# A change to a kernel

A Trainium2 kernel in raw Bass. Each change is traced through the code before it is run; then its result is given, and at the end why.

## The inputs

From the reference program:

~~~python
kernel_name = 'mk_xattn_ffn_d1_seqx_r4_1aa149'
~~~

The reference program's inputs, by name, type and shape:

~~~text
x: float32 [16, 100, 512]
ctx_2048: float32 [16, 361, 512]
mask_BxS2_bk0: bool [16, 361]
L0_xattn_norm_w: float32 [512]
L0_xattn_wq: float32 [512, 512]
L0_xattn_wk: float32 [512, 512]
L0_xattn_wv: float32 [512, 512]
L0_xattn_wo: float32 [512, 512]
L0_xattn_wg: float32 [512, 512]
L0_ffn_in_gamma: float32 [512]
L0_ffn_in_beta: float32 [512]
L0_ffn_agg_w: float32 [512, 512]
L0_ffn_agg_b: float32 [512]
L0_ffn_pn_gamma: float32 [512]
L0_ffn_pn_beta: float32 [512]
L0_ffn_d1_w: float32 [512, 2048]
L0_ffn_d1_b: float32 [2048]
L0_ffn_d2_w: float32 [2048, 512]
L0_ffn_d2_b: float32 [512]
L0_ffn_bc_w: float32 [512, 512]
L0_ffn_bc_b: float32 [512]
L0_ffn_gate_w: float32 [512, 512]
L0_ffn_gate_b: float32 [512]
L0_ffn_out_gamma: float32 [512]
L0_ffn_out_beta: float32 [512]
~~~

## The kernel

This version passes the check below. Parts that the changes do not touch are left out, as marked.

~~~python
from contextlib import ExitStack
import concourse.bass as bass
from concourse import mybir
F32 = mybir.dt.float32
F32R = mybir.dt.float32r
BF16 = mybir.dt.bfloat16
I32 = mybir.dt.int32
ALU = mybir.AluOpType
ACT = mybir.ActivationFunctionType
AX_X = mybir.AxisListType.X
B, L, D, M = 16, 100, 512, 361
NH, HD = 16, 32
P = 128
KD = D // P
GB = 4
NG = B // GB
GL = GB * L
F = 2048
FJ = F // D
FS = F // P
STEPS = 4
TAIL = M // 4
HEAD_ROWS = M - TAIL
SCALE = float(HD) ** -0.5
EPS_LN, EPS_IN = 1e-5, 1e-6
# ... lines 26 to 33 left out
        self.units = 8
        self.lots = GB if full else 1
        self.group_units = self.units * self.lots
        self.lot_keys = self.keys * (1 if full else GB)
        self.chunks = [(c, min(P, self.keys - c)) for c in range(0, self.keys, P)]
        self.v_tiles = len(self.chunks) if full else GB
# ... lines 40 to 46 left out
def xattn_ffn(nc, a):
    ctx = ExitStack()
    with ctx:
        def sb(name, shape, dt=F32):
            return ctx.enter_context(nc.sbuf_tensor(name, shape, dt))
        def sem(name):
            return ctx.enter_context(nc.semaphore(name))
        def parts_at(names, at):
            out = []
            for name, n in names:
                out.append(nc.alloc_sbuf_tensor_at(name, [P, KD, n], F32R, offset=at, align_bytes=32))
                at += KD * n * 4
            return out
        x = sb("x", [L, B, D])
        at_w = nc.sbuf_base
# ... lines 62 to 71 left out
        c_arena = sb("c_arena", [P, 2888])
# ... lines 73 to 84 left out
        ident = sb("ident", [P, P])
        pick = sb("pick", [P, B])
        ones = sb("ones", [1, B])
# ... lines 88 to 101 left out
        rstd1 = sb("rstd1", [L, B])
# ... lines 103 to 115 left out
        agg, bc = (o_arena[:, i * KD * D:(i + 1) * KD * D].rearrange("p (k n) -> p k n", k=KD) for i in range(2))
        wq_h, wq_l, wg_h, wg_l = parts_at([("wq_h", D), ("wq_l", D), ("wg_h", D), ("wg_l", D)], at_w)
# ... lines 118 to 123 stand in the diff
                 "wo": (stage, wo_h, wo_l, False), "fg": (stage, fg_h, fg_l, False)}
        d1 = w_arena[:, :].rearrange("p (k n) -> p k n", k=KD)
# ... lines 126 to 128 left out
        d2 = kv_arena[:, :].rearrange("p (k n) -> p k n", k=FS)
# ... lines 130 to 134 left out
        probs = [c_arena[0:L, KD * M + i * UNIT:KD * M + (i + 1) * UNIT] for i in range(2)]
        hid = parts = c_arena[:, 0:D]
        z_t = c_arena[:, D:D + FS * B]
        thought = c_arena[0:B, 800:800 + D]
# ... lines 139 to 145 stand in the diff
        norm_w, in_gamma, in_beta, gate_b, bc_b = (vecs[:, i, :] for i in range(5))
        pn_gamma, pn_beta = (pn_vecs[:, i, :] for i in range(2))
        ps_s = ctx.enter_context(nc.psum_tensor("ps_s", [P, 2, 512], F32))
        ps_pt = ctx.enter_context(nc.psum_tensor("ps_pt", [P, 2, 512], F32))
# ... lines 150 to 155 stand in the diff
        w_loaded = {n: sem(f"{n}_loaded") for n in ("wq", "wk", "wg", "wv", "wo", "fg", "agg", "bc", "d1", "d2")}
        last_row_loaded, bias_row_loaded = sem("last_row_loaded"), sem("bias_row_loaded")
        stored = [sem(f"stored{s}") for s in range(GB)]
        warmed = sem("warmed")
        filled, zeroed, hid_zeroed, bias_made, picks_made, flag_step, flag_set, half_made = (
            sem(n) for n in ("filled", "zeroed", "hid_zeroed", "bias_made", "picks_made", "flag_step", "flag_set",
                             "half_made"))
        high_made = {n: sem(f"{n}_high_made") for n in ("wq", "wg", "wo", "fg")}
        low_made = {n: sem(f"{n}_low_made") for n in ("wq", "wg", "wo", "fg")}
        st_made, mv_made, var_ready, rstd_ready, norm_ready = (
            sem(n) for n in ("st_made", "mv_made", "var_ready", "rstd_ready", "norm_ready"))
        xt_done, xt_high, xt_kept, back1_done = (sem(n) for n in ("xt_done", "xt_high", "xt_kept", "back1_done"))
        done = {k: sem(f"{k}_done") for k in ("q", "k", "v", "g", "o", "fg")}
        kept = {k: sem(f"{k}_kept") for k in ("q", "k", "v", "g", "o", "fg")}
        scored, maxed, shifted, raised, summed, inverted, weighted, divided, turned, turn_kept, mixed_v, mix_high, mix_kept = (
            sem(n) for n in ("scored", "maxed", "shifted", "raised", "summed", "inverted", "weighted", "divided",
                             "turned", "turn_kept", "mixed_v", "mix_high", "mix_kept"))
        x1_ready, st1_made, mv1_made, mean1_ready, var1_ready, rstd1_ready = (
            sem(n) for n in ("x1_ready", "st1_made", "mv1_made", "mean1_ready", "var1_ready", "rstd1_ready"))
        norm2_ready, tr2_done, tr2_high, tr2_used = (
# ... lines 176 to 186 stand in the diff
             "o_eps_added", "o_rstd_ready", "o_scaled", "x_biased", "out_ready"))
        tail, full = Geometry(False), Geometry(True)
# ... lines 189 to 198 stand in the diff
            if geo.full:
                r = slice(64 * (u % 2), 64 * (u % 2) + 64)
                return att[r, u // 2, b * L:(b + 1) * L], ps_pv[r, 0:L]
            t = 2 * (u % 2)
            return att[:, t:t + 2, b * L:(b + 1) * L], ps_pv[:, 0:2 * L].rearrange("p (k n) -> p k n", k=2)
# ... lines 204 to 208 left out
        def is_first(g):
            return isinstance(g, int) and g == 0
# ... lines 211 to 218 left out
        passed = {n: sem(f"{n}_passed") for n in ("pe", "act", "dve", "pool")}
        def wait_apart(name, eng, signal, value):
            eng.wait_ge(signal, value)
            eng.sem_inc(passed[name], 1)
# ... lines 223 to 231 left out
        def _(sp):
# ... lines 233 to 235 left out
            def load_w(name, dst):
                sp.dma_start(dst, a[name]).then_inc(w_loaded[name], 16)
            def load_ctx(geo, i):
                src = a["ctx_full"] if geo.full else a["ctx_tail"]
                sp.dma_start(ctx_t[:, 0:KD * geo.lot_keys],
                             src[bass.ds(i, 1)].rearrange("a p n -> p (a n)")).then_inc(ctx_loaded, 16)
            def load_mask_row(geo):
                src = a["mask_row_full"] if geo.full else a["mask_row_tail"]
                sp.dma_start(mask_row[:, 0:NG * geo.keys], src).then_inc(mask_row_loaded, 16)
            def load_rest():
# ... lines 246 to 248 left out
                for dst, name in ((pick, "pick"), (pn_vecs, "pn_vecs"), (d1b, "d1b")):
                    sp.dma_start(dst[:], a[name]).then_inc(row_loaded, 16)
                for dst, name in ((gamma_row, "out_gamma"), (beta_row, "out_beta")):
                    sp.dma_start(dst[:, :], a[name].to_broadcast([L, D])).then_inc(row_loaded, 16)
                sp.wait_ge(low_made["wg"], KD)
                load_w("wo", stage[:, :, :])
            sp.dma_start(mask_any[:, :], a["mask"][:, 0:HEAD_ROWS]).then_inc(mask_loaded, 16)
            load_w("wk", wk)
            def attend(geo):
                load_ctx(geo, 0)
                load_x(0, GB, x_first_loaded)
                sp.dma_start(ident[:, :], a["ident"]).then_inc(const_loaded, 16)
                sp.dma_start(vecs[:, :, :], a["vecs"]).then_inc(const_loaded, 16)
                load_w("wq", wq_raw)
                load_mask_row(geo)
                load_rest()
                with sp.Fori(1, NG * geo.lots) as i:
                    sp.wait_ge(done["v"], geo.v_tiles * i)
# ... lines 267 to 277 stand in the diff
            for dst, name in ((agg_b, "agg_b"), (d2_b, "d2_b")):
# ... lines 279 to 285 stand in the diff
                    sp.wait_ge(out_ready, GB * g + s + 1)
                    sp.dma_start(a["out"][bass.ds(GB * g + s, 1)].rearrange("b l d -> l (b d)"),
                                 final[:, s, :]).then_inc(stored[s], 16)
            for s in range(GB):
                sp.wait_ge(stored[s], 16 * NG)
        @block.tensor
        def _(pe):
            mm_uses = []
# ... lines 294 to 297 left out
            def project(kind, count, rows, cols, mats, need=()):
                use = len(mm_uses)
                bank = ps_mm[use % 2]
                if use >= 2:
                    kind2, count2 = mm_uses[use - 2]
                    pe.wait_ge(kept[kind2], count2)
# ... lines 304 to 307 left out
                mm.then_inc(done[kind], 1)
                mm_uses.append((kind, count))
            def turn_x(n, b, after=None):
                if b:
                    pe.wait_ge(xt_kept, GB * n + b)
                elif after is not None:
                    pe.wait_ge(x1_ready, GB * after + GB)
# ... lines 315 to 341 left out
            def scores(geo, g, lot, u):
# ... lines 343 to 351 left out
                for k in range(2):
# ... lines 353 to 356 left out
                    bias = mask_bias[:, bass.ds(g * geo.keys, geo.keys)]
                    if geo.bank_heads > 1:
                        bias = bias.unsqueeze(1).to_broadcast([GB, geo.bank_heads, geo.keys])
# ... lines 360 to 375 left out
            def mix_values(geo, g, lot, u):
# ... lines 377 to 381 left out
                pe.wait_ge(kept["v"], geo.v_tiles * i + (geo.v_tiles if geo.full else geo.batch(lot, u) + 1))
# ... lines 383 to 392 left out
                mm.then_inc(mixed_v, 1)
            def turn_back(g, b, bank=ps_tr):
                if b and bank is ps_tr:
                    pe.wait_ge(x1_ready, GB * g + b)
                pe.wait_ge(kept["o"], KD * g + KD)
# ... lines 398 to 407 stand in the diff
                for k in range(KD):
                    t = pe.transpose(x2_bank(s, b)[:, k * L:(k + 1) * L], normed[:, b % 2, k * P:(k + 1) * P],
                                     ident[0:L, 0:L])
                t.then_inc(tr2_done, 1)
            def gate(s, m):
                project("fg", KD * s + m + 1, P, GL, in_parts(fg_h, fg_l, *x2_parts(s), m),
                        [(low_made["fg"], KD), (tr2_used, GB * s + GB)])
            def tail_part():
# ... lines 416 to 423 left out
                def body(g, last):
                    mm_uses[:] = [("q", KD - 1), ("q", KD)] if is_first(g) else [("o", KD * g - 1), ("o", KD * g)]
                    for u in range(tail.units):
# ... lines 427 to 429 left out
                        if u < GB:
                            project_v(tail, g, u)
                            if not is_first(g):
                                turn_back(g - 1, u)
                        else:
# ... lines 435 to 440 stand in the diff
                        project_k(tail, n, 0)
                        turn_x(n, 1)
# ... lines 443 to 449 left out
                        project_k(tail, n, 3)
                        mix_values(tail, g, 0, 7)
# ... lines 452 to 476 stand in the diff
            def full_part():
                pe.wait_ge(bias_made, 1)
                pe.wait_ge(picks_made, 1)
                with pe.Fori(0, NG) as g:
# ... lines 481 to 500 left out
                    pe.wait_ge(mix_kept, full.group_units * g + full.group_units)
                    for m in range(KD):
                        project_o(g, m)
                    for b in range(GB):
# ... lines 505 to 512 stand in the diff
            pe.wait_ge(filled, 3)
            def turn_thought(i):
# ... lines 515 to 518 left out
            def think(s, n, half):
# ... lines 520 to 536 left out
                pe.wait_ge(hid_ready, s + 1)
                for i in range(KD):
                    for j in range(FJ):
                        mm = pe.matmul(ps_s[32 * j:32 * j + 32, 1, :], hid_t[:, KD * i + j, :], d2[:, KD * j + i, :],
                                       start=(i == 0), stop=(i == KD - 1))
                mm.then_inc(down_done, 1)
# ... lines 543 to 558 stand in the diff
            pe.wait_ge(bias_row_loaded, 32)
# ... lines 560 to 575 stand in the diff
            pe.wait_ge(w_loaded["bc"], 16)
            pe.wait_ge(tht_ready, STEPS + 2)
# ... lines 578 to 580 left out
            pe.wait_ge(up_kept, STEPS + 1)
            for m in range(KD):
                mm = pe.matmul(ps_pv[:, m * B:(m + 1) * B], hid[:, m * P:(m + 1) * P], pick[:, :], start=True,
                               stop=True)
            mm.then_inc(bc_done, 1)
# ... lines 586 to 595 stand in the diff
        def _(act):
            act.wait_ge(filled, 3)
            act.activation(warm[:, 0:1], ones[:, 0:1], ACT.Exp).then_inc(warmed, 1)
            def split_high(name, k, values_made=None):
                raw, high, _, scaled = split[name]
                act.wait_ge(w_loaded[name], 16)
                if scaled:
                    act.wait_ge(const_loaded, 32)
                    c = act.activation(high[:, k, :], raw[:, k, :], ACT.Copy, scale=norm_w[:, k:k + 1])
                else:
                    if values_made:
                        act.wait_ge(done["v"], values_made)
                    c = act.activation(high[:, k, :], raw[:, k, :], ACT.Copy)
                c.then_inc(high_made[name], 1)
            def keep_x_high(n, b):
                act.wait_ge(xt_done, GB * n + b + 1)
                act.activation(x_h[:, :, b * L:(b + 1) * L], ps_tr[:, 0:GL].rearrange("p (k n) -> p k n", k=KD),
                               ACT.Copy).then_inc(xt_high, 1)
            def keep_x2(s, b):
                act.wait_ge(tr2_done, GB * s + b + 1)
                act.activation(x2_parts(s)[0][:, :, b * L:(b + 1) * L],
                               x2_bank(s, b)[:, 0:GL].rearrange("p (k n) -> p k n", k=KD), ACT.Copy
                               ).then_inc(tr2_high, 1)
            def keep_gate(s, m):
                act.wait_ge(done["fg"], KD * s + m + 1)
                act.activation(gates[:, bass.ds(s, 1), m, :].rearrange("p a n -> p (a n)"), ps_mm[m % 2][:, 0:GL],
                               ACT.Tanh, bias=half_gate_b[:, m:m + 1], scale=0.5).then_inc(kept["fg"], 1)
            def keep_q(n, m):
                act.wait_ge(done["q"], KD * n + m + 1)
                act.activation(q_t[:, m, :], ps_mm[m % 2][:, 0:GL], ACT.Copy).then_inc(kept["q"], 1)
# ... lines 626 to 649 left out
            def keep_turned(geo, g, lot, u):
# ... lines 651 to 658 left out
                else:
                    dst = probs_t[0:TAIL, :].rearrange("p (k n) -> p k n", k=2)
                    act.activation(dst, ps_pt[0:TAIL, :, 0:4 * L], ACT.Copy).then_inc(turn_kept, 1)
            def keep_mixed(geo, g, lot, u):
                unit = geo.group_units * g + geo.units * lot + u
                b = geo.batch(lot, u)
                act.wait_ge(mixed_v, unit + 1)
                dst, src = mixed_view(geo, u, b, att_h)
                act.activation(dst, src, ACT.Copy).then_inc(mix_high, 1)
            def tail_part():
# ... lines 669 to 678 left out
                def body(g, last):
                    for u in range(tail.units):
# ... lines 681 to 687 left out
                        if u >= 2:
                            keep_mixed(tail, g, 0, u - 2)
# ... lines 690 to 710 stand in the diff
                    keep_x_high(n, 1)
                    keep_turned(tail, g, 0, 6)
                    keep_k(tail, n, 1, ps_mm[1])
# ... lines 714 to 723 left out
            def full_part():
# ... lines 725 to 728 left out
                with act.Fori(0, NG) as g:
# ... lines 730 to 736 left out
                    for lot in range(GB):
# ... lines 738 to 748 left out
                        for u in (6, 7):
                            keep_turned(full, g, lot, u)
# ... lines 751 to 768 stand in the diff
                act.wait_ge(up_done, s + 1)
                act.activation(hid, ps_s[:, 0, :], ACT.Copy).then_inc(up_kept, 1)
                if half == 0:
                    keep_x2(n, 1)
                act.wait_ge(z_ready, s + 1)
                act.activation(hid_t[:, :, 0:B], z_t.rearrange("p (f b) -> p f b", f=FS),
                               ACT.Gelu).then_inc(hid_ready, 1)
                if half == 0:
                    keep_x2(n, 2)
                act.wait_ge(down_done, s + 1)
                act.activation(parts, ps_s[:, 1, :], ACT.Copy).then_inc(down_kept, 1)
                if half == 0:
                    keep_x2(n, 3)
                keep_gate(n, 2 * half)
                keep_gate(n, 2 * half + 1)
            with act.Fori(0, STEPS // 2) as i:
                for half in range(2):
                    think(2 * i + half, i + 2, half)
            act.wait_ge(up_done, STEPS + 1)
# ... lines 788 to 809 stand in the diff
            dve.memset(flag_a[:, :], 0.0).then_inc(flag_step, 1)
# ... lines 811 to 826 left out
            def variance(g):
                dve.wait_ge(mv_made, GB * g + GB)
                dve.tensor_scalar(vr[:, :].unsqueeze(2), mv[:, :, 1:2],
                                  1.0 + EPS_IN, EPS_LN * EPS_IN, ALU.mult, ALU.add).then_inc(var_ready, 1)
            def normalise(g, b):
                if b >= 2:
                    dve.wait_ge(xt_done, GB * g + b - 1)
                if b == 0:
                    dve.wait_ge(rstd_ready, g + 1)
                i = GB * g + b
                dve.tensor_scalar(normed[:, b % 2, :], x[:, bass.ds(i, 1), :].rearrange("p a n -> p (a n)"),
                                  mv[:, b, 0:1], rstd[:, b:b + 1],
                                  ALU.subtract, ALU.mult).then_inc(norm_ready, 1)
            def keep_x(g, b):
                dve.wait_ge(xt_high, GB * g + b + 1)
                cols = slice(b * L, (b + 1) * L)
                dve.tensor_tensor(x_l[:, :, cols], ps_tr[:, 0:GL].rearrange("p (k n) -> p k n", k=KD),
                                  x_h[:, :, cols].bitcast(F32), ALU.subtract).then_inc(xt_kept, 1)
            def split_low(name, k):
                raw, high, low, scaled = split[name]
                dve.wait_ge(high_made[name], k + 1)
                if scaled:
                    c = dve.scalar_tensor_tensor(out=low[:, k, :], in0=raw[:, k, :], scalar=norm_w[:, k:k + 1],
                                                 in1=high[:, k, :].bitcast(F32), op0=ALU.mult, op1=ALU.subtract)
                else:
                    c = dve.tensor_tensor(low[:, k, :], raw[:, k, :], high[:, k, :].bitcast(F32), ALU.subtract)
                c.then_inc(low_made[name], 1)
            def keep_mixed_low(geo, g, lot, u):
                dve.wait_ge(mix_high, geo.group_units * g + geo.units * lot + u + 1)
                b = geo.batch(lot, u)
                dst, src = mixed_view(geo, u, b, att_l)
                dve.tensor_tensor(dst, src, mixed_view(geo, u, b, att_h)[0].bitcast(F32), ALU.subtract
                                  ).then_inc(mix_kept, 1)
# ... lines 860 to 894 left out
            def invert_sum(geo, g, lot, u):
                unit = geo.group_units * g + geo.units * lot + u
                dve.wait_ge(raised, unit + 1)
                sm, inv, mx = (per_head(t, geo, u) for t in (row_sum, row_inv, row_max))
                dve.tensor_reduce(sm.rearrange("p (k h) -> p k h", k=2), probs_view(geo, u), AX_X,
                                  ALU.add).then_inc(summed, 1)
                dve.wait_ge(summed, unit + 1)
                dve.reciprocal(inv, sm).then_inc(inverted, 1)
                dve.wait_ge(inverted, unit + 1)
                dve.scalar_tensor_tensor(out=inv, in0=mx, scalar=ALIVE, in1=inv, op0=ALU.is_gt,
                                         op1=ALU.mult).then_inc(weighted, 1)
# ... lines 906 to 911 left out
            def add_to_x(g, b, bank):
                i = GB * g + b
                dve.wait_ge(back1_done, i + 1)
                row = x[:, bass.ds(i, 1), :].rearrange("p a n -> p (a n)")
                dve.scalar_tensor_tensor(out=row, in0=bank[0:L, :], scalar=0.5, in1=row, op0=ALU.mult,
                                         op1=ALU.add).then_inc(x1_ready, 1)
            def statistics1(g, b):
                i = GB * g + b
                row = x[:, bass.ds(i, 1), :].rearrange("p a n -> p (a n)")
# ... lines 921 to 933 left out
            def normalise2(s, b):
                if b >= 2:
                    dve.wait_ge(tr2_done, GB * s + b - 1)
                if b == 0:
                    dve.wait_ge(rstd1_ready, s + 1)
                i = GB * s + b
                dve.tensor_scalar(normed[:, b % 2, :], x[:, bass.ds(i, 1), :].rearrange("p a n -> p (a n)"),
                                  mean1[:, bass.ds(i, 1)], rstd1[:, bass.ds(i, 1)],
                                  ALU.subtract, ALU.mult).then_inc(norm2_ready, 1)
            def keep_x2_low(s, b):
                dve.wait_ge(tr2_high, GB * s + b + 1)
                cols = slice(b * L, (b + 1) * L)
                high, low = x2_parts(s)
                dve.tensor_tensor(low[:, :, cols], x2_bank(s, b)[:, 0:GL].rearrange("p (k n) -> p k n", k=KD),
                                  high[:, :, cols].bitcast(F32), ALU.subtract).then_inc(tr2_used, 1)
# ... lines 949 to 951 left out
            def tail_part():
# ... lines 953 to 965 left out
                def body(g, last):
                    n = g + 1
                    for u in range(tail.units):
                        subtract_max(tail, g, 0, u)
                        if u >= 3:
                            keep_mixed_low(tail, g, 0, u - 3)
                        if u >= 1:
                            invert_sum(tail, g, 0, u - 1)
# ... lines 974 to 981 stand in the diff
                            if not last:
                                statistics(n, u)
                            if not is_first(g):
# ... lines 985 to 1003 stand in the diff
                        for b, bank in enumerate((ps_tr, ps_pt[:, 0, :], ps_pt[:, 1, :], ps_s[:, 0, :])):
# ... lines 1005 to 1008 left out
            def full_part():
# ... lines 1010 to 1013 left out
                def body(g, last):
# ... lines 1015 to 1030 left out
                    if not last:
                        for b in range(GB):
# ... lines 1033 to 1045 stand in the diff
                wait_apart("dve", dve, th_st_made, i + 1)
                dve.bn_aggr(th_mv[:, :], th_st[:, :]).then_inc(th_mv_made, 1)
                dve.wait_ge(th_mv_made, i + 1)
                dve.tensor_scalar(th_var[:, :], th_mv[:, 1:2], scale, eps, ALU.mult, ALU.add).then_inc(th_var_ready, 1)
            def normalise_thought(src, i):
# ... lines 1051 to 1056 stand in the diff
                                  gamma.unsqueeze(2).to_broadcast([P, KD, B]), ALU.mult).then_inc(tht_scaled, 1)
# ... lines 1058 to 1080 stand in the diff
                if half == 0:
                    normalise2(n, 1)
                    keep_x2_low(n, 0)
                    normalise2(n, 2)
                dve.wait_ge(upt_done, s + 1)
                dve.tensor_tensor(z_t.rearrange("p (i j b) -> p i j b", i=KD, j=FJ),
                                  ps_pt[:, 0, :].rearrange("p (i j b) -> p i j b", i=KD, j=FJ)[:, :, :, 0:B],
                                  d1b[:, :, :].unsqueeze(3).to_broadcast([P, KD, FJ, B]), ALU.add).then_inc(z_ready, 1)
                if half == 0:
                    keep_x2_low(n, 1)
# ... lines 1091 to 1101 stand in the diff
            dve.wait_ge(bc_done, 1)
            for m in range(KD):
                dve.tensor_scalar(bc_half[:, m, :], ps_pv[:, m * B:(m + 1) * B], bc_b[:, m:m + 1], 0.5, ALU.add,
                                  ALU.mult).then_inc(bc_ready, 1)
            dve.wait_ge(bc_ready, KD)
            dve.wait_ge(kept["fg"], KD * NG)
            def finish(g, s):
# ... lines 1109 to 1111 left out
                dve.scalar_tensor_tensor(out=final[:, s, :], in0=final[:, s, :], scalar=o_rstd[:, s:s + 1],
                                         in1=x[:, bass.ds(i, 1), :].rearrange("p a n -> p (a n)"), op0=ALU.mult,
                                         op1=ALU.add).then_inc(out_ready, 1)
            def output(g, s):
# ... lines 1116 to 1122 stand in the diff
                dve.wait_ge(o_ready, i + 1)
                dve.tensor_scalar(o_minus[:, s:s + 1], o_sum[:, s:s + 1], -1.0 / D, None, ALU.mult
                                  ).then_inc(o_minus_ready, 1)
                dve.tensor_scalar(o_mean[:, s:s + 1], o_sum[:, s:s + 1], -float(D) ** -1.5, None, ALU.mult
# ... lines 1127 to 1130 left out
                dve.scalar_tensor_tensor(out=final[:, s, :], in0=mixed[:, s, :], scalar=o_minus[:, s:s + 1],
                                         in1=gamma_row[:, :], op0=ALU.add, op1=ALU.mult).then_inc(o_scaled, 1)
            each_out(dve, output)
            finish(NG - 1, GB - 2)
            finish(NG - 1, GB - 1)
        @block.gpsimd
        def _(pool):
# ... lines 1138 to 1143 stand in the diff
            def rstd1_of(g):
                pool.wait_ge(var1_ready, g + 1)
                pool.tensor_tensor(rstd1[:, bass.ds(GB * g, GB)], vr1[:, bass.ds(GB * g, GB)], minus_half[:, 0:GB],
                                   ALU.pow).then_inc(rstd1_ready, 1)
            def divide(geo, g, lot, u):
# ... lines 1149 to 1152 left out
                pool.tensor_tensor(w, w, inv, ALU.mult).then_inc(divided, 1)
# ... lines 1154 to 1156 left out
            pool.tensor_scalar(half_gate_b[:, :], gate_b, 0.5, None, ALU.mult).then_inc(half_made, 1)
            def tail_part():
                def body(g, last):
                    for u in range(tail.units):
                        if u == GB + 1 and not last:
                            rstd_of(g + 1)
# ... lines 1163 to 1168 stand in the diff
            def full_part():
                def body(g, last):
                    for lot in range(GB):
                        for u in range(full.units):
                            divide(full, g, lot, u)
                    rstd1_of(g)
# ... lines 1175 to 1180 stand in the diff
            pool.memset(hid_t, 0.0).then_inc(hid_zeroed, 1)
            def thought_rstd(i):
# ... lines 1183 to 1188 left out
            def out_stage(g, s):
                i = GB * g + s
                row = x[:, bass.ds(i, 1), :].rearrange("p a n -> p (a n)")
                wait_apart("pool", pool, o_ready, i + 1)
                pool.tensor_tensor(row, row, beta_row[:, :], ALU.add).then_inc(x_biased, 1)
# ... lines 1194 to 1200 left out
def kernel(**inputs):
# ... lines 1202 to 1215 left out
    last = ctx_t[:, :, :, HEAD_ROWS:].reshape(KD, P, NG, GB, TAIL)
# ... lines 1217 to 1247 left out
~~~

## The check

Each version is built for the chip and then run in the instruction-level simulator with its race detector on. The run must end, and the outputs must be finite and agree with the reference within bounds. A version can fail by a data race, a semaphore race, a deadlock, NaN or inf, wrong values, a read of memory that it has not written, or a refusal by the build. The simulator fills memory that was never written with NaN and refuses most reads of bytes that still belong to an earlier tile.

## Change 1, to the kernel above

~~~diff
--- before.py
+++ after.py
@@ -118,6 +118,7 @@
         wo_h, wo_l = parts_at([("wo_h", D), ("wo_l", D)], at_o)
         fg_h, fg_l = parts_at([("fg_h", D), ("fg_l", D)], at_kv)
         x_h, x_l = parts_at([("x_h", GL), ("x_l", GL)], at_t + 2 * KD * GL * 4)
+        x2a_h, x2a_l = parts_at([("x2a_h", GL), ("x2a_l", GL)], at_w)
         att_h, att_l = parts_at([("att_h", GL), ("att_l", GL)], at_a)
         wq_raw = a_arena[:, 0:KD * D].rearrange("p (k n) -> p k n", k=KD)
         split = {"wq": (wq_raw, wq_h, wq_l, True), "wg": (stage, wg_h, wg_l, True),
@@ -139,7 +140,7 @@
         hid_t = c_arena[:, 800 + D:800 + D + FS * 32].rearrange("p (f n) -> p f n", f=FS)
         last_row, th_norm = stage[0:B, 0, :], stage[0:B, 1, :]
         agg_b, d2_b = stage[0:1, 2, :], stage[0:1, 3, :]
-        lift = c_arena[:, 0:2 * KD * L].rearrange("p (s k n) -> p s k n", s=2, k=KD)
+        lift = c_arena[:, 0:GB * KD * L].rearrange("p (s k n) -> p s k n", s=GB, k=KD)
         mixed = kv_arena[0:L, 0:GB * D].rearrange("p (s n) -> p s n", s=GB)
         final = kv_arena[0:L, GB * D:2 * GB * D].rearrange("p (s n) -> p s n", s=GB)
         squares = kv_arena[0:L, 2 * GB * D:3 * GB * D].rearrange("p (s n) -> p s n", s=GB)
@@ -150,6 +151,7 @@
         ps_mm = [ctx.enter_context(nc.psum_tensor(f"ps_mm{i}", [P, 512], F32)) for i in range(2)]
         ps_pv = ctx.enter_context(nc.psum_tensor("ps_pv", [P, 512], F32))
         ps_tr = ctx.enter_context(nc.psum_tensor("ps_tr", [P, 512], F32))
+        back_bank = [ps_mm[0], ps_mm[1], ps_tr, ps_pt[:, 0, :]]
         x_first_loaded, x_rest_loaded, ctx_loaded, const_loaded, mask_loaded, mask_row_loaded, row_loaded = (
             sem(n) for n in ("x_first_loaded", "x_rest_loaded", "ctx_loaded", "const_loaded", "mask_loaded",
                              "mask_row_loaded", "row_loaded"))
@@ -176,11 +178,12 @@
             sem(n) for n in ("norm2_ready", "tr2_done", "tr2_high", "tr2_used"))
         th_ready, th_st_made, th_mv_made, th_var_ready, th_rstd_ready, th_normed = (
             sem(n) for n in ("th_ready", "th_st_made", "th_mv_made", "th_var_ready", "th_rstd_ready", "th_normed"))
+        th_kept = sem("th_kept")
         (tht_done, tht_scaled, tht_ready, up_done, up_kept, upt_done, z_ready, hid_ready, down_done,
-         down_kept, sum_done) = (sem(n) for n in (
+         down_kept) = (sem(n) for n in (
              "tht_done", "tht_scaled", "tht_ready", "up_done", "up_kept", "upt_done", "z_ready",
-             "hid_ready", "down_done", "down_kept", "sum_done"))
-        agg_done, bc_done, bc_ready = sem("agg_done"), sem("bc_done"), sem("bc_ready")
+             "hid_ready", "down_done", "down_kept"))
+        bc_done, bc_ready = sem("bc_done"), sem("bc_ready")
         (lifted, back_done, o_ready, o_minus_ready, o_mean_ready, o_var_ready, o_eps_added, o_rstd_ready,
          o_scaled, x_biased, out_ready) = (sem(n) for n in (
              "lifted", "back_done", "o_ready", "o_minus_ready", "o_mean_ready", "o_var_ready",
@@ -189,10 +192,12 @@
         def first_splits(u):
             return {0: [("wg", 0)], 1: [("wg", 1)], 2: [("wg", 2), ("wg", 3)],
                     5: [("wo", 0)], 6: [("wo", 1), ("wo", 2)], 7: [("wo", 3)]}.get(u, [])
+        def fg_splits(u):
+            return {4: [0, 1], 5: [2], 6: [3]}.get(u, [])
         def x2_parts(s):
-            return (x_h, x_l) if is_first(s) else (att_h, att_l)
+            return ((x2a_h, x2a_l), (x_h, x_l))[s] if isinstance(s, int) else (att_h, att_l)
         def x2_bank(s, b):
-            return ps_tr if b % 2 == 0 else ps_mm[1]
+            return ps_tr if isinstance(s, int) or b % 2 == 0 else ps_mm[1]
         def gates_of(g, s):
             return gates[:, bass.ds(g, 1), :, s * L:(s + 1) * L].rearrange("p a k n -> p (a k) n")
         def mixed_view(geo, u, b, att):
@@ -267,11 +272,10 @@
                     load_ctx(geo, i)
                 sp.wait_ge(low_made["wo"], KD)
                 load_w("fg", stage[:, :, :])
-                sp.wait_ge(done["g"], KD * NG)
-                load_w("d1", d1)
-                sp.wait_ge(mixed_v, geo.group_units * NG)
-                sp.dma_start(d2[:, 0:KD, :], a["d2"][:, 0:KD, :]).then_inc(w_loaded["d2"], 16)
             branch(sp, lambda: attend(tail), lambda: attend(full))
+            sp.wait_ge(done["g"], KD * NG)
+            sp.wait_ge(done["fg"], KD)
+            load_w("d1", d1)
             sp.wait_ge(done["o"], KD * NG)
             load_w("agg", agg)
             sp.wait_ge(low_made["fg"], KD)
@@ -279,7 +283,7 @@
                 sp.dma_start(dst, a[name]).then_inc(bias_row_loaded, 16)
             sp.wait_ge(x1_ready, B)
             sp.dma_start(last_row, x[L - 1:L, :, :]).then_inc(last_row_loaded, 16)
-            sp.dma_start(d2[:, KD:FS, :], a["d2"][:, KD:FS, :]).then_inc(w_loaded["d2"], 16)
+            load_w("d2", d2)
             load_w("bc", bc)
             with sp.Fori(0, NG) as g:
                 for s in range(GB):
@@ -398,10 +402,12 @@
                 for k in range(KD):
                     t = pe.transpose(bank[0:L, k * P:(k + 1) * P], gate_t[:, k, b * L:(b + 1) * L], ident[:, :])
                 t.then_inc(back1_done, 1)
-            def turn_x2(s, b, last_use=None):
-                if b == 1:
-                    kind, count = last_use or ("fg", KD * s)
-                    pe.wait_ge(kept[kind], count)
+            def turn_x2(s, b):
+                if isinstance(s, int):
+                    if s or b:
+                        pe.wait_ge(tr2_used, GB * s + b)
+                elif b == 1:
+                    pe.wait_ge(kept["fg"], KD * s)
                 elif b >= 2:
                     pe.wait_ge(tr2_used, GB * s + b - 1)
                 pe.wait_ge(norm2_ready, GB * s + b + 1)
@@ -435,6 +441,10 @@
                             project_g(g, u - GB)
                         if u >= 2:
                             mix_values(tail, g, 0, u - 2)
+                        if last and u >= GB:
+                            if u == GB:
+                                pe.wait_ge(x1_ready, GB * g)
+                            turn_x2(0, u - GB)
                     n = g + 1
                     if not last:
                         turn_x(n, 0, None if is_first(g) else g - 1)
@@ -452,25 +462,24 @@
                         for m in range(KD):
                             project_q(n, m)
                     else:
-                        pe.wait_ge(x1_ready, GB * g)
-                        turn_x2(0, 0)
-                        turn_x2(0, 1, mm_uses[-1])
+                        gate(0, 0)
+                        turn_x2(1, 0)
                         turn_probs(tail, g, 0, 6)
-                        turn_x2(0, 2)
                         mix_values(tail, g, 0, 6)
-                        turn_x2(0, 3)
+                        gate(0, 1)
+                        turn_x2(1, 1)
                         turn_probs(tail, g, 0, 7)
-                        gate(0, 0)
+                        gate(0, 2)
+                        turn_x2(1, 2)
                         mix_values(tail, g, 0, 7)
-                        gate(0, 1)
+                        gate(0, 3)
+                        turn_x2(1, 3)
                     pe.wait_ge(mix_kept, tail.units * g + tail.units)
                     for m in range(KD):
                         project_o(g, m)
                     if last:
                         for b, bank in enumerate((ps_tr, ps_pt[:, 0, :], ps_pt[:, 1, :], ps_s[:, 0, :])):
                             turn_back(g, b, bank)
-                        gate(0, 2)
-                        gate(0, 3)
                 pe.wait_ge(bias_made, 1)
                 pe.wait_ge(picks_made, 1)
                 each_group(pe, body)
@@ -505,8 +514,9 @@
                         turn_back(g, b)
                     pe.wait_ge(x1_ready, GB * g + GB)
                 mm_uses[:] = [("o", KD * NG - 1), ("o", KD * NG)]
-                for b in range(GB):
-                    turn_x2(0, b, mm_uses[-1])
+                for s in range(2):
+                    for b in range(GB):
+                        turn_x2(s, b)
                 for m in range(KD):
                     gate(0, m)
             branch(pe, tail_part, full_part)
@@ -543,16 +553,15 @@
                 if half == 0:
                     turn_x2(n, 3)
                 pe.matmul(ps_pv[0:B, :], ones[:, :], d2_b, start=True, stop=False)
+                wait_apart("pe", pe, th_kept, s + 1)
+                pe.matmul(ps_pv[0:B, :], ident[0:B, 0:B], thought, start=False, stop=False)
                 pe.wait_ge(down_kept, s + 1)
-                pe.matmul(ps_pv[0:B, :], pick[:, :], parts, start=False, stop=True).then_inc(sum_done, 1)
+                pe.matmul(ps_pv[0:B, :], pick[:, :], parts, start=False, stop=True).then_inc(th_ready, 1)
                 mm_uses[:] = [("fg", KD * n + 2 * half - 1), ("fg", KD * n + 2 * half)]
                 gate(n, 2 * half)
                 gate(n, 2 * half + 1)
-            for b in range(GB):
-                turn_x2(1, b)
-            mm_uses[:] = [("fg", KD - 1), ("fg", KD)]
-            gate(1, 0)
-            gate(1, 1)
+            for m in range(KD - 1):
+                gate(1, m)
             turn_thought(0)
             pe.wait_ge(w_loaded["agg"], 16)
             pe.wait_ge(row_loaded, 16 * 5)
@@ -560,16 +569,15 @@
             pe.wait_ge(tht_ready, 1)
             for k in range(KD):
                 pe.matmul(ps_pv[0:B, :], th_t[:, k, 0:B], agg[:, k, :], start=(k == 0), stop=False)
-            pe.matmul(ps_pv[0:B, :], ones[:, :], agg_b, start=False, stop=True).then_inc(agg_done, 1)
-            gate(1, 2)
-            gate(1, 3)
+            pe.matmul(ps_pv[0:B, :], ones[:, :], agg_b, start=False, stop=True).then_inc(th_ready, 1)
+            gate(1, KD - 1)
             pe.wait_ge(w_loaded["d1"], 16)
-            pe.wait_ge(w_loaded["d2"], 32)
+            pe.wait_ge(w_loaded["d2"], 16)
             pe.wait_ge(hid_zeroed, 1)
             with pe.Fori(0, STEPS // 2) as i:
                 for half in range(2):
                     think(2 * i + half, i + 2, half)
-            pe.wait_ge(th_ready, STEPS + 1)
+            pe.wait_ge(th_kept, STEPS + 1)
             for k in range(KD):
                 t = pe.transpose(ps_pt[:, 1, k * B:(k + 1) * B], thought[:, k * P:(k + 1) * P], ident[0:B, 0:B])
             t.then_inc(tht_done, 1)
@@ -586,10 +594,10 @@
             def back(g, s):
                 i = GB * g + s
                 pe.wait_ge(lifted, i + 1)
-                if s >= 2 or not isinstance(g, int) or g:
-                    pe.wait_ge(o_ready, i - 1)
+                if not is_first(g):
+                    pe.wait_ge(o_ready, i - GB + 1)
                 for k in range(KD):
-                    t = pe.transpose(ps_mm[s % 2][0:L, k * P:(k + 1) * P], lift[:, s % 2, k, :], ident[:, :])
+                    t = pe.transpose(back_bank[s][0:L, k * P:(k + 1) * P], lift[:, s, k, :], ident[:, :])
                 t.then_inc(back_done, 1)
             each_out(pe, back)
         @block.scalar
@@ -690,21 +698,24 @@
                         if is_first(g):
                             for name, k in first_splits(u):
                                 split_high(name, k)
-                        if u >= GB and last:
-                            split_high("fg", u - GB, tail.v_tiles * NG)
+                        if last and u >= GB:
+                            keep_x2(0, u - GB)
+                            for k in fg_splits(u):
+                                split_high("fg", k, tail.v_tiles * NG)
                     n = g + 1
                     if last:
-                        keep_x2(0, 0)
-                        keep_x2(0, 1)
+                        keep_gate(0, 0)
+                        keep_x2(1, 0)
                         keep_turned(tail, g, 0, 6)
-                        keep_x2(0, 2)
                         keep_mixed(tail, g, 0, 6)
-                        keep_x2(0, 3)
+                        keep_gate(0, 1)
+                        keep_x2(1, 1)
                         keep_turned(tail, g, 0, 7)
-                        keep_gate(0, 0)
+                        keep_gate(0, 2)
+                        keep_x2(1, 2)
                         keep_mixed(tail, g, 0, 7)
-                        for m in range(1, KD):
-                            keep_gate(0, m)
+                        keep_gate(0, 3)
+                        keep_x2(1, 3)
                         return
                     keep_x_high(n, 0)
                     keep_k(tail, n, 0, ps_mm[0])
@@ -751,18 +762,17 @@
                             keep_mixed(full, g, lot, u)
                 for k in range(KD):
                     split_high("fg", k, full.v_tiles * NG * GB)
-                for b in range(GB):
-                    keep_x2(0, b)
+                for s in range(2):
+                    for b in range(GB):
+                        keep_x2(s, b)
                 for m in range(KD):
                     keep_gate(0, m)
             act.wait_ge(half_made, 1)
             branch(act, tail_part, full_part)
-            for b in range(GB):
-                keep_x2(1, b)
-            for m in range(KD):
+            for m in range(KD - 1):
                 keep_gate(1, m)
+            keep_gate(1, KD - 1)
             def think(s, n, half):
-                act.wait_ge(th_ready, s + 1)
                 act.activation(warm[:, 1:2], ones[:, 0:1], ACT.Gelu).then_inc(warmed, 1)
                 if half == 0:
                     keep_x2(n, 0)
@@ -788,22 +798,23 @@
             act.activation(hid, ps_s[:, 0, :], ACT.Copy).then_inc(up_kept, 1)
             def raise_gate(g, s):
                 i = GB * g + s
-                if not (is_first(g) and s < 2):
-                    act.wait_ge(back_done, i - 1)
+                if not is_first(g):
+                    act.wait_ge(back_done, i - GB + 1)
                 for k in range(KD):
                     row = bc_half[:, k, bass.ds(i, 1)]
-                    c = act.activation(lift[:, s % 2, k, :], gates_of(g, s)[:, k, :], ACT.Identity, bias=row,
+                    c = act.activation(lift[:, s, k, :], gates_of(g, s)[:, k, :], ACT.Identity, bias=row,
                                        scale=row)
                 c.then_inc(lifted, 1)
             def measure_out(g, s):
                 i = GB * g + s
-                if not (isinstance(g, int) and i == NG * GB - 1):
-                    raise_gate(g + (s + 1) // GB, (s + 1) % GB)
+                if not (isinstance(g, int) and i >= NG * GB - 2):
+                    raise_gate(g + (s + 2) // GB, (s + 2) % GB)
                 act.wait_ge(o_mean_ready, i + 1)
                 act.activation(squares[:, s, :], mixed[:, s, :], ACT.Square, bias=o_mean[:, s:s + 1],
                                scale=float(D) ** -0.5, accum_out=o_var[:, s:s + 1]).then_inc(o_var_ready, 1)
             act.wait_ge(bc_ready, KD)
             raise_gate(0, 0)
+            raise_gate(0, 1)
             each_out(act, measure_out)
         @block.vector
         def _(dve):
@@ -974,8 +985,8 @@
                         if is_first(g):
                             for name, k in first_splits(u):
                                 split_low(name, k)
-                        if u >= GB and last:
-                            split_low("fg", u - GB)
+                        if last and u >= GB:
+                            keep_x2_low(0, u - GB)
                         if u < GB:
                             if not is_first(g):
                                 add_to_x(g - 1, u, ps_tr)
@@ -985,19 +996,32 @@
                                 statistics1(g - 1, u)
                         if u == GB and not last:
                             variance(n)
-                        prepare, keep, i = (normalise2, keep_x2_low, 0) if last else (normalise, keep_x, n)
-                        if u >= tail.units - 2:
-                            prepare(i, u - tail.units + 2)
+                        if last and u >= GB - 1:
+                            normalise2((u - GB + 1) // GB, (u - GB + 1) % GB)
+                        if not last and u >= tail.units - 2:
+                            normalise(n, u - tail.units + 2)
                     keep_mixed_low(tail, g, 0, 5)
-                    keep(i, 0)
-                    invert_sum(tail, g, 0, 7)
-                    prepare(i, 2)
-                    keep(i, 1)
-                    keep_mixed_low(tail, g, 0, 6)
-                    prepare(i, 3)
-                    keep(i, 2)
-                    keep(i, 3)
-                    keep_mixed_low(tail, g, 0, 7)
+                    if last:
+                        normalise2(1, 1)
+                        invert_sum(tail, g, 0, 7)
+                        keep_x2_low(1, 0)
+                        keep_mixed_low(tail, g, 0, 6)
+                        normalise2(1, 2)
+                        keep_x2_low(1, 1)
+                        normalise2(1, 3)
+                        keep_x2_low(1, 2)
+                        keep_mixed_low(tail, g, 0, 7)
+                        keep_x2_low(1, 3)
+                    else:
+                        keep_x(n, 0)
+                        invert_sum(tail, g, 0, 7)
+                        normalise(n, 2)
+                        keep_x(n, 1)
+                        keep_mixed_low(tail, g, 0, 6)
+                        normalise(n, 3)
+                        keep_x(n, 2)
+                        keep_x(n, 3)
+                        keep_mixed_low(tail, g, 0, 7)
                     for m in range(KD):
                         gate_output(g, m)
                     if last:
@@ -1033,13 +1057,10 @@
                             statistics(g + 1, b)
                         variance(g + 1)
                 each_group(dve, body)
-                for k in range(KD):
-                    split_low("fg", k)
-                for b in range(GB):
-                    normalise2(0, b)
-                    if b:
-                        keep_x2_low(0, b - 1)
-                keep_x2_low(0, GB - 1)
+                for s in range(2):
+                    for b in range(GB):
+                        normalise2(s, b)
+                        keep_x2_low(s, b)
             branch(dve, tail_part, full_part)
             def measure(src, i, scale, eps):
                 dve.bn_stats(th_st[:, :], src).then_inc(th_st_made, 1)
@@ -1051,6 +1072,9 @@
                 dve.wait_ge(th_rstd_ready, i + 1)
                 dve.tensor_scalar(th_norm, src, th_mv[:, 0:1], th_rstd[:, 0:1], ALU.subtract,
                                   ALU.mult).then_inc(th_normed, 1)
+            def keep_thought(i):
+                dve.wait_ge(th_ready, i + 1)
+                dve.tensor_copy(thought, ps_pv[0:B, :]).then_inc(th_kept, 1)
             def scale_thought(i, gamma, beta):
                 dve.wait_ge(tht_done, i + 1)
                 dve.tensor_tensor(th_t0[:, :, :], ps_pt[:, 1, 0:KD * B].rearrange("p (k n) -> p k n", k=KD),
@@ -1058,23 +1082,17 @@
                 dve.wait_ge(tht_scaled, i + 1)
                 dve.tensor_tensor(th_t[:, :, 0:B], th_t0[:, :, :], beta.unsqueeze(2).to_broadcast([P, KD, B]),
                                   ALU.add).then_inc(tht_ready, 1)
-            for b in range(GB):
-                normalise2(1, b)
-                if b:
-                    keep_x2_low(1, b - 1)
-            keep_x2_low(1, GB - 1)
             dve.wait_ge(last_row_loaded, 16)
             measure(last_row, 0, 1.0 + EPS_IN, EPS_LN * EPS_IN)
             normalise_thought(last_row, 0)
             dve.wait_ge(filled, 3)
             dve.wait_ge(row_loaded, 16 * 5)
             scale_thought(0, in_gamma, in_beta)
-            dve.wait_ge(agg_done, 1)
-            dve.tensor_copy(thought, ps_pv[0:B, :]).then_inc(th_ready, 1)
             def think(s, n, half):
                 wait_apart("dve", dve, th_ready, s + 1)
-                measure(thought, s + 1, 1.0, EPS_IN)
-                normalise_thought(thought, s + 1)
+                measure(ps_pv[0:B, :], s + 1, 1.0, EPS_IN)
+                normalise_thought(ps_pv[0:B, :], s + 1)
+                keep_thought(s)
                 if half == 0:
                     normalise2(n, 0)
                 scale_thought(s + 1, pn_gamma, pn_beta)
@@ -1091,11 +1109,10 @@
                     normalise2(n, 3)
                     keep_x2_low(n, 2)
                     keep_x2_low(n, 3)
-                dve.wait_ge(sum_done, s + 1)
-                dve.tensor_tensor(thought, ps_pv[0:B, :], thought, ALU.add).then_inc(th_ready, 1)
             with dve.Fori(0, STEPS // 2) as i:
                 for half in range(2):
                     think(2 * i + half, i + 2, half)
+            keep_thought(STEPS)
             dve.wait_ge(tht_done, STEPS + 2)
             dve.tensor_copy(th_t[:, :, 0:B], ps_pt[:, 1, 0:KD * B].rearrange("p (k n) -> p k n", k=KD)
                             ).then_inc(tht_ready, 1)
@@ -1116,7 +1133,7 @@
                 i = GB * g + s
                 dve.wait_ge(back_done, i + 1)
                 dve.scalar_tensor_tensor(out=mixed[:, s, :], in0=x[:, bass.ds(i, 1), :].rearrange("p a n -> p (a n)"),
-                                         scalar=rstd1[:, bass.ds(i, 1)], in1=ps_mm[s % 2][0:L, :], op0=ALU.mult,
+                                         scalar=rstd1[:, bass.ds(i, 1)], in1=back_bank[s][0:L, :], op0=ALU.mult,
                                          op1=ALU.add, accum_out=o_sum[:, s:s + 1]).then_inc(o_ready, 1)
                 if not (is_first(g) and s < 2):
                     finish(g if s >= 2 else g - 1, (s - 2) % GB)
@@ -1138,6 +1155,11 @@
             for dst, v in ((ones, 1.0), (minus_half, -0.5), (th_t, 0.0)):
                 pool.memset(dst[:], v).then_inc(filled, 1)
             pool.wait_ge(filled, 3)
+            def split_fg_low(k):
+                raw, high, low, _ = split["fg"]
+                pool.wait_ge(high_made["fg"], k + 1)
+                pool.tensor_tensor(low[:, k, :], raw[:, k, :], high[:, k, :].bitcast(F32), ALU.subtract
+                                   ).then_inc(low_made["fg"], 1)
             def rstd_of(g):
                 pool.wait_ge(var_ready, g + 1)
                 pool.tensor_tensor(rstd[:, :], vr[:, :], minus_half[:, 0:GB], ALU.pow).then_inc(rstd_ready, 1)
@@ -1163,6 +1185,9 @@
                         divide(tail, g, 0, u)
                         if u == GB - 1 and not is_first(g):
                             rstd1_of(g - 1)
+                        if last:
+                            for k in fg_splits(u + 1):
+                                split_fg_low(k)
                     if last:
                         rstd1_of(g)
                 each_group(pool, body)
@@ -1175,6 +1200,8 @@
                     if not last:
                         rstd_of(g + 1)
                 each_group(pool, body)
+                for k in range(KD):
+                    split_fg_low(k)
             branch(pool, tail_part, full_part)
             branch(pool, lambda: pool.wait_ge(turned, tail.group_units * NG),
                    lambda: pool.wait_ge(turned, full.group_units * NG))
~~~

### Trace

1. Hunks in order.
- `x2a_h/x2a_l` [P,KD,GL] F32R at `at_w`, over `wq_h, wq_l` and `d1`.
- `lift` grows from 2 to 4 slots, `c_arena[:, 0:1600]`.
- `back_bank` = ps_mm[0], ps_mm[1], ps_tr, ps_pt[:,0].
- New semaphore `th_kept`; `sum_done`, `agg_done` removed.
- `fg_splits`; `x2_parts` picks x2a (s=0), x_h (s=1), att (register s); `x2_bank` is ps_tr for int s.
- SP: `d1` loads after `done["g"]` 16 and `done["fg"]` 4; `d2` becomes one load after `x1_ready` 16.
- PE: `turn_x2` waits rewritten; groups 0 and 1 are turned, and `gate(0,·)` runs, in the last tail group; `think` adds `thought` by an identity matmul; `back` uses 4 banks.
- ACT: same reorder; `th_ready` wait removed from `think`; `raise_gate` runs two ahead.
- DVE: fg low splits removed; `measure` reads ps_pv; `keep_thought` added.
- Pool: `split_fg_low`.

2. Does x2a overwrite live weights? One part is 4·400·4 = 6400 B, so the pair covers 0..12800 of `at_w`. `wq_h` is 0..8192, `wq_l` 8192..16384, `wg_h` starts at 16384. `project_g` in the last group is therefore untouched. The last `project_q(3, m)` runs in group 2's epilogue. ACT `keep_x2(0,0)` waits `tr2_done` 1, a later PE instruction, and the Trainium skill, "TensorE: Matmul & The Clock Gate", states matmuls complete in program order. In the full branch the turns follow the whole loop. Both writers (`keep_x2`, `keep_x2_low`) precede the reader through `tr2_used, GB*s+GB` in `gate`.

3. `d1` over x2a: the last reader is `gate(0,3)`, which makes `done["fg"]` 4, and SP waits exactly that. wg is covered by `done["g"]` 16. `d2` over kv_arena (FS·512·4 = 32768 B): the second part of the load previously stood at this line, so parts k≥4 were free here, and k<4 needed `mixed_v` complete. `done["o"]` 16, waited earlier on SP, follows `mix_kept` 32 on PE, which follows `mixed_v`. Could fg lie inside d2? fg_h/fg_l sit at `at_kv` (line 119), while `d2` views `kv_arena` from its start, and `gate` reads fg during `think` alongside d2. The old code already loaded all of `d2[:, 0:FS]` while gates remained, so the byte set written is unchanged and disjointness is a property of the passing layout; the definition of `at_kv` is left out. The PE wait of 16 matches one DMA.

4. ps_tr in the last tail group (g=3). `turn_back(2,u)` for u=0..3 writes it; `add_to_x(2,3)` makes `x1_ready` 12. PE waits `x1_ready, GB*g` = 12 at u=4 before `turn_x2(0,0)`. Later turns wait `tr2_used` 1, 2, 3, then 4..7 for s=1; each is the DVE read that follows the ACT read via `tr2_high`. The final `turn_back(3,0,ps_tr)` has b=0 and waits only `kept["o"]` 16. Is `keep_x2_low(1,3)` done by then? On DVE it stands before the `gate_output(g, m)` loop. The body of `gate_output` is left out; the printed queue order puts the ps_tr read ahead of it, as it did `keep(i, 3)` before.

5. `normed` slots. DVE issues `normalise2` (0,0) at u=3, (0,1)..(0,3) at u=4..6, (1,0) at u=7. b≥2 waits `tr2_done` b−1. (1,0) rewrites slot 0, last read by `turn_x2(0,2)`, with no `tr2_done` wait; but `keep_x2_low(0,3)` at u=7 precedes it and waits `tr2_high` 4, hence `tr2_done` 4. That also covers (1,1) on slot 1. Full branch alternates normalise and keep, so each is covered. (1,0) waits `rstd1_ready` 2, long met: pool made `rstd1_of(1)` in group 2.

6. x_h/x_l rewritten by `keep_x2(1,·)` and `keep_x2_low(1,·)`: the last readers are `project_g(3,·)` at u=4..7, before `turn_x2(1,0)` on PE. `keep_x2(1,0)` waits `tr2_done` 5. Ordered. att for register s=2: `think` follows `project_o` on PE likewise.

7. Deadlock over fg splits? `gate(0,0)` needs `low_made["fg"]` 4 and `tr2_used` 4. ACT makes highs at u=4 (0,1), 5 (2), 6 (3). Pool waits `high_made` 1, 2 after `divide` u=3, 3 after u=4, 4 after u=5. ACT at u=4 reaches `keep_x2(0,0)` after `keep_mixed(2)`, needing PE's `mix_values(2)` and `normalise2(0,0)` from DVE u=3; these need divides up to about 2 or 3, already issued. The same holds one unit later each time: pool blocks after `divide(u)` on ACT iteration u+1, which by the printed lag (mix u−2, epilogue turns 6 and 7, so turn of unit u−2) needs divides ≤ u−1. Lines 681–687 are left out. In the epilogue PE `gate(0,0)`, `turn_x2(1,0)`, `turn_probs(6)` match ACT's order term for term. DVE `keep_x2_low(1,0)` follows `invert_sum(7)`, which needs ACT iteration 7, ahead of the epilogue. No cycle shows.

8. ps_mm banks. `keep_gate` reads `ps_mm[m % 2]`; `project` uses `len(mm_uses) % 2`. Last group: 2 seeded, 4 v, 4 g = 10, so gates take uses 10..13, banks 0,1,0,1; o takes 14..17; `gate(1,m)` takes 18..21, waiting `kept["o"]` 15, 16, then fg 5, 6. Full branch: 2 seeded + 4 = 6, parity even. Does `branch` trace full after tail, leaving `mm_uses` in the full state for the shared code? If so, `gate(1,0)` waits `kept["fg"]` 3 and `gate(1,1)` waits `kept["fg"]` 4, since the reset `mm_uses[:] = [("fg", KD-1), ("fg", KD)]` was removed but that state equals it.

9. Follow that into the tail branch. Before, the last projections into `ps_mm` in the tail branch were `gate(0,2)`, `gate(0,3)` after `project_o`, so fg 3, 4 was right for them. Now the last users are `project_o(3,2)`, `project_o(3,3)`, and fg 3, 4 says nothing about them. But `turn_back(g, b, bank)` stands between and waits `pe.wait_ge(kept["o"], KD * g + KD)` = 16. That closes it.

10. Thought chain. `th_ready`: agg gives 1, step s gives s+2. DVE step s waits s+1, reads ps_pv three times, `th_kept` becomes s+1. PE's next write is `pe.matmul(ps_pv[0:B, :], ones, d2_b, start=True)`, placed before `wait_apart("pe", pe, th_kept, s + 1)`. Is it ordered after `keep_thought(s)`'s read? DVE runs `keep_thought(s)`, then `scale_thought` and the `z_ready` add; ACT waits `z_ready` s+1 and raises `hid_ready`; PE waits `hid_ready` s+1 before that matmul. The chain passes through a later DVE instruction, and the Trainium skill, "PSUM — Partial Sum Buffer", gives VectorE a strict FIFO queue. It is a read followed by a write, which this covers. One PSUM input per DVE instruction; all fp32. The agg matmul and `bc` write: `th_kept` 5 precedes the final transposes and `bc_done`. `thought` rewrite at s+1 waits `th_ready` s+2, after the identity matmul's read. First `thought` write now follows the same agg signal.

11. ACT's removed wait guarded only the `warm[:, 1:2]` write from `ones`. Its neighbours are `keep_gate` instructions with waits; successive warm writes are on one engine with waited instructions between.

12. Output stage. `lift` 0..1600 overlaps hid, z_t, thought, hid_t; `act.wait_ge(bc_ready, KD)` follows `bc_done`, after all PE reads of them. Slot reuse at i waits `back_done` i−3: i=4 waits 1, i=15 waits 12. Banks: `o_ready` i−3 likewise. ACT at i=0 raises 2, at i=13 raises 15; `each_out` is left out, and the guard form is kept. ps_tr's last read `keep_x2_low(3,2)` and ps_pt[:,0]'s `z_t` add precede `bc_ready` on DVE.

13. No fault is established. The riskiest new accesses are the `start=True` write to ps_pv ahead of the `th_kept` wait, closed by `pe.wait_ge(hid_ready, s + 1)`, and `gate(1,0)` on ps_mm[0], closed by `kept["o"]` 16. A residual race there or in unseen lines remains possible. The forecast is a pass.

Verdict before the run: it passes the check (chance of passing: 62 in 100).

### Result

The version passed the check.

## Why change 1 passed

A near version failed with a data race:

~~~text
PsumBankConflict: PSUM bank conflict (core 0): DVE READ(ps_pv) and the earlier Activation READ(ps_pv) both use PSUM bank 6, partitions 0-31, and nothing orders them: the earlier instruction is Activation instruction #257 and engine DVE is only synchronized with Activation instructions through #254.
Prior Instruction I-4690 : ACT Activation wait:S[th_ready]>=1 out=[dt.float32@c_arena_set+800:[[2888, 16], [1, 512]]] in=[dt.float32@ps_pv_set:[[512, 16], [1, 512]], 0, 1, 0] func=ActivationFunctionType.Copy  update:S[th_kept]++1
Current Instruction I-7626 : DVE BNStats out=[dt.float32@th_st_set:[[6, 16], [1, 6]]] in=[dt.float32@ps_pv_set:[[512, 16], [1, 512]]]  update:S[th_st_made]++1
~~~

From that version to this one:

~~~diff
--- before.py
+++ after.py
@@ -554,5 +554,5 @@
                     turn_x2(n, 3)
                 pe.matmul(ps_pv[0:B, :], ones[:, :], d2_b, start=True, stop=False)
-                pe.wait_ge(th_kept, s + 1)
+                wait_apart("pe", pe, th_kept, s + 1)
                 pe.matmul(ps_pv[0:B, :], ident[0:B, 0:B], thought, start=False, stop=False)
                 pe.wait_ge(down_kept, s + 1)
@@ -772,8 +772,4 @@
             for m in range(KD - 1):
                 keep_gate(1, m)
-            def keep_thought(i):
-                act.wait_ge(th_ready, i + 1)
-                act.activation(thought, ps_pv[0:B, :], ACT.Copy).then_inc(th_kept, 1)
-            keep_thought(0)
             keep_gate(1, KD - 1)
             def think(s, n, half):
@@ -794,5 +790,4 @@
                 if half == 0:
                     keep_x2(n, 3)
-                keep_thought(s + 1)
                 keep_gate(n, 2 * half)
                 keep_gate(n, 2 * half + 1)
@@ -1078,4 +1073,7 @@
                 dve.tensor_scalar(th_norm, src, th_mv[:, 0:1], th_rstd[:, 0:1], ALU.subtract,
                                   ALU.mult).then_inc(th_normed, 1)
+            def keep_thought(i):
+                dve.wait_ge(th_ready, i + 1)
+                dve.tensor_copy(thought, ps_pv[0:B, :]).then_inc(th_kept, 1)
             def scale_thought(i, gamma, beta):
                 dve.wait_ge(tht_done, i + 1)
@@ -1095,4 +1093,5 @@
                 measure(ps_pv[0:B, :], s + 1, 1.0, EPS_IN)
                 normalise_thought(ps_pv[0:B, :], s + 1)
+                keep_thought(s)
                 if half == 0:
                     normalise2(n, 0)
@@ -1114,4 +1113,5 @@
                 for half in range(2):
                     think(2 * i + half, i + 2, half)
+            keep_thought(STEPS)
             dve.wait_ge(tht_done, STEPS + 2)
             dve.tensor_copy(th_t[:, :, 0:B], ps_pt[:, 1, 0:KD * B].rearrange("p (k n) -> p k n", k=KD)
~~~

The likeliest break was the bank of `ps_pv`. This change makes DVE take its statistics straight from PSUM: `measure(ps_pv[0:B, :], s + 1, 1.0, EPS_IN)`, and the same rows must also be copied to `thought`.

In the near version ACT made that copy, `act.activation(thought, ps_pv[0:B, :], ACT.Copy)`. It waited on `th_ready`, as DVE's `think` does, so one increment released both engines. The message names the pair: I-4690 (ACT Copy, `th_ready>=1`) and I-7626 (DVE BNStats), bank 6, partitions 0-31, with nothing between them. The rule comes from the Trainium skill, "PSUM — Partial Sum Buffer": two engines on one bank and quadrant at once collide, reads against reads included, with an error and mostly wrong data for the readers. The message agrees.

The passing version makes the copy `dve.tensor_copy(thought, ps_pv[0:B, :]).then_inc(th_kept, 1)`, called by `keep_thought(s)` after `normalise_thought` and by `keep_thought(STEPS)`. All printed readers of the thought in `ps_pv` then sit on one queue. The remaining cross-engine pair without a direct wait is DVE's copy and PE's next `start=True` write, issued ahead of its `th_kept` wait. It follows `pe.wait_ge(hid_ready, s + 1)`, which needs `z_ready`, raised by a DVE instruction later than the copy. The simulator accepted that chain; on a chip it is not run. In the passing kernel before the change, `measure` read `thought` in SBUF.

The trace in hindsight. One detail is left open and two are found false. Step 8 gives `gate(1,0)` and `gate(1,1)` two different waits, `kept["o"]` 15 and 16 and, if `branch` traces full after tail, `kept["fg"]` 3 and 4; the shared code can carry only one pair, and the step does not settle which. Step 10 lists the agg matmul under `th_kept` 5, but that matmul comes before any `th_kept` increment, and of these two writes the wait covers only the later `bc` write. Step 11 calls the neighbours of the `warm` write `keep_gate` instructions, but the instruction after it is `keep_x2(n, 0)` or the `hid` copy. Step 10 decided it: it followed the three DVE reads of `ps_pv` and closed PE's `start=True` write through `z_ready` and `hid_ready`. It never asked whether a second engine reads that bank, nor stated the read-against-read rule that the near version broke. Step 9 closed the removed `mm_uses` reset with `kept["o"]` 16. Steps 3 (`at_kv`), 4 (`gate_output`), 7 (ACT's unit loop) and 12 (`each_out`) rested on left-out lines; step 8 left open the tracing order of `branch`. The pass settles, for the simulator, the fg and `d2` layout, the `ps_tr` order before `turn_back` and the absence of a cycle over the fg splits.

To carry over. When a change moves a read from SBUF to a PSUM tile, list every engine that reads that bank and quadrant. Two engines released by the same semaphore value are not ordered by it and, on one bank and quadrant, can collide even if both only read, so check that the readers share one queue or that one is ordered after the other's completion.
